# A change to a kernel

A Trainium2 kernel in Tile for eight cores. Each change is traced through the code before it is run; then its result is given, and at the end why.

## The inputs

From the reference program:

~~~python
kernel_name = 'mk_sandwich_d1_jaxref_r4_25b3a3'
~~~

The reference program's inputs, by name, type and shape, before any split over the cores:

~~~text
L0_attn_x: bfloat16 [16, 512, 256]
L0_attn_proj_local: bfloat16 [256, 256]
L0_attn_proj_global: bfloat16 [256, 256]
L0_attn_Wl_in: bfloat16 [768, 256]
L0_attn_bl_in: bfloat16 [768]
L0_attn_Wl_out: bfloat16 [256, 256]
L0_attn_bl_out: bfloat16 [256]
L0_attn_Wg_in: bfloat16 [768, 256]
L0_attn_bg_in: bfloat16 [768]
L0_attn_Wg_out: bfloat16 [256, 256]
L0_attn_bg_out: bfloat16 [256]
L0_attn_fusion_w: bfloat16 [2]
L0_attn_ln_gamma: bfloat16 [256]
L0_attn_ln_beta: bfloat16 [256]
L0_ffn_w_router: bfloat16 [256, 32]
L0_ffn_w_gate: bfloat16 [32, 256, 256]
L0_ffn_w_up: bfloat16 [32, 256, 256]
L0_ffn_w_down: bfloat16 [32, 256, 256]
~~~

## The kernel

This version passes the check below. Parts that the changes do not touch are left out, as marked.

~~~python
import numpy as np
import ml_dtypes
import concourse.bass as bass
from concourse import mybir
from concourse.libnrt import PhysicalAddress, get_dma_mask_from_physical, logical_to_physical_core_id
F32 = mybir.dt.float32
BF = mybir.dt.bfloat16
I32 = mybir.dt.int32
U32 = mybir.dt.uint32
ACT = mybir.ActivationFunctionType
OP = mybir.AluOpType
AX = mybir.AxisListType
GROUPS = [list(range(8))]
CAP = 320
SAFE = 76.0
PASS_MAX = 128.0
def input_shard_spec():
    ax = ("core_a", "core_b", "hbm")
    return {
        "L0_ffn_w_gate": (ax, None, None),
        "L0_ffn_w_up": (ax, None, None),
        "L0_ffn_w_down": (ax, None, None),
    }
def kernel(tc, ins, outs):
# ... lines 25 to 56 left out
    rows_d = [nc.dram_tensor(f"rows{w}", [256, 256], BF) for w in range(4)]
    TA = nc.dram_tensor("tokens_early", [6144, 256], BF)
    TB = nc.dram_tensor("tokens_late", [2048, 256], BF)
    Fl = nc.dram_tensor("f_local", [1280, 256], BF)
    Fa = nc.dram_tensor("f_all", [10240, 256], BF)
    FlB = nc.dram_tensor("f_local_late", [1536, 256], BF)
    FaB = nc.dram_tensor("f_all_late", [12288, 256], BF)
    with (
        tc.tile_pool(name="const", bufs=1) as cp,
        tc.tile_pool(name="work", bufs=2) as wp,
        tc.tile_pool(name="big", bufs=1) as bp,
        tc.tile_pool(name="pt", bufs=6) as ptp,
        tc.tile_pool(name="psS", bufs=2, space=bass.MemoryType.PSUM) as psS,
        tc.tile_pool(name="psO", bufs=2, space=bass.MemoryType.PSUM) as psO,
        tc.tile_pool(name="psM", bufs=1, space=bass.MemoryType.PSUM) as psM,
        tc.tile_pool(name="psQ", bufs=1, space=bass.MemoryType.PSUM) as psQ,
    ):
        def misc():
            return psM.tile([128, 512], F32, name="misc")
        def miscq():
            return psQ.tile([128, 512], F32, name="miscq")
        def miscb(shape):
            return psM.tile(shape, BF, name="misc")
        xs = cp.tile([128, 8, 256], BF, name="xs")
        xv = ins["L0_attn_x"].rearrange("b s d -> (b s) d").rearrange("(w r t p) d -> r p w t d", w=4, r=8, t=2, p=128)
        def load_x(w):
            nc.sync.dma_start(out=xs[:, 2 * w:2 * w + 2, :], in_=xv[bass.ds(pid, 1), :, w].rearrange("a p t d -> (a p) t d"))
        nc.scalar.preload_act_table_set("natural_log_exp_and_others")
        cbt = cp.tile([128, 1024], BF, name="cbt")
# ... lines 86 to 89 left out
        proj = [cp.tile([128, 2, 256], BF, name=f"proj{t}") for t in range(2)]
        win = [cp.tile([128, 6, 256], BF, name=f"win{t}") for t in range(2)]
        wout = [cp.tile([128, 2, 256], BF, name=f"wout{t}") for t in range(2)]
        binr = [cp.tile([1, 768], BF, name=f"binr{t}") for t in range(2)]
        bor = [cp.tile([1, 256], BF, name=f"bor{t}") for t in range(2)]
        def load_win(q, t):
            q.dma_start(out=win[t][:], in_=ins[f"L0_attn_W{names[t][0]}_in"].rearrange("(n p) j -> p n j", p=128))
        def load_proj(q, t):
            q.dma_start(out=proj[t][:], in_=ins[f"L0_attn_proj_{names[t]}"].rearrange("(i p) j -> p i j", p=128))
# ... lines 99 to 104 left out
        cft = cp.tile([128, 256], F32, name="cft")
        nc.gpsimd.dma_start(out=cft[:], in_=cf_d[:, :])
        fw = cp.tile([128, 2], BF, name="fw")
# ... lines 108 to 115 left out
        gam = cp.tile([128, 256], BF, name="gam")
        nc.gpsimd.dma_start(out=gam[:], in_=ins["L0_attn_ln_gamma"].rearrange("(o d) -> o d", o=1).to_broadcast([128, 256]))
        bet = cp.tile([128, 256], BF, name="bet")
        nc.gpsimd.dma_start(out=bet[:], in_=ins["L0_attn_ln_beta"].rearrange("(o d) -> o d", o=1).to_broadcast([128, 256]))
        wr = cp.tile([128, 2, 32], BF, name="wr")
        nc.sync.dma_start(out=wr[:], in_=ins["L0_ffn_w_router"].rearrange("(i p) e -> p i e", p=128))
        pct = cp.tile([128, 32], F32, name="pct")
        nc.sync.dma_start(out=pct[:], in_=pc_d[bass.ds(pid, 1)].rearrange("a p c -> (a p) c"))
        wg = cp.tile([128, 4, 2, 256], BF, name="wg")
        wu = cp.tile([128, 4, 2, 256], BF, name="wu")
        wd = cp.tile([128, 4, 2, 256], BF, name="wd")
        iotar = cp.tile([128, 128, 16], BF, name="iotar")
        ones = cp.tile([128, 128], BF, name="ones")
        nc.gpsimd.memset(ones[:], 1.0)
        onesf = cp.tile([1, 128], F32, name="onesf")
        nc.vector.memset(onesf[:], 1.0)
        land_t = cp.tile([128, 16640], BF, name="land")
        land = land_t[:, 0:16384]
        V = [land_t[:, 12288 + t * 2176:12288 + (t + 1) * 2176].rearrange("p (t h d) -> p t h d", t=8, h=16) for t in range(2)]
        Ve = cp.tile([128, 4, 16, 17], BF, name="Ve")
        for t in range(2):
            nc.gpsimd.memset(V[t][:, :, :, 16:17], 1.0)
        em1 = cp.tile([128, 2], F32, name="em1")
        zw = cp.tile([128, 512], BF, name="zw")
        nc.vector.memset(zw[:], 0.0)
        for _ in range(10):
            ps = psS.tile([128, 2, 512], F32, name="S")
            nc.tensor.matmul(ps[:, 0, :], lhsT=zw[:, 0:128], rhs=zw[:], start=True, stop=True, skip_group_check=True)
        def transp(dst, src, k=128):
            nc.tensor.transpose(dst, src, ident[0:k, 0:k])
        G = cp.tile([128, 10, 256], BF, name="G")
        hTe = cp.tile([128, 2, 1280], BF, name="hTe")
        aT = cp.tile([128, 2, 1280], BF, name="aT")
        ye = cp.tile([128, 4, 3, 256], BF, name="ye")
        def scratch(tile, off, shape):
            n = int(np.prod(shape))
            letters = "abc"[:len(shape)]
            flat = tile[:].rearrange("p x y -> p (x y)") if len(tile[:].shape) == 3 else tile[:].rearrange("p x y z -> p (x y z)")
            v = flat[:, off:off + n]
            if len(shape) == 1:
                return v
            return v.rearrange(f"p ({' '.join(letters)}) -> p {' '.join(letters)}", **{l: k for l, k in zip(letters, shape)})
        wf = [cp.tile([128, 2, 768], BF, name=f"wf{t}") for t in range(2)]
        wo_t = [cp.tile([128, 2, 256], BF, name=f"wo{t}") for t in range(2)]
        oTt = [cp.tile([128, 2, 256], BF, name=f"woT{t}") for t in range(2)]
        bcol = [cp.tile([128, 6], F32, name=f"bcol{t}") for t in range(2)]
        bvc = [cp.tile([128, 2], BF, name=f"bvc{t}") for t in range(2)]
        gmax = cp.tile([128, 2, 2], F32, name="gmax")
        def fold(ty):
            pT = scratch(hTe, 512 * ty, (2, 256))
            wT = scratch(ye, 1536 * ty, (2, 768))
            ps = psQ.tile([128, 2, 2, 128], BF, name="miscq")
# ... lines 168 to 171 left out
            ps = psS.tile([128, 2, 8, 128], BF, name="S")
# ... lines 173 to 184 left out
            for i in range(2):
                S = psS.tile([128, 2, 512], F32, name="S")
# ... lines 187 to 192 left out
        def bound(ty):
            bq = wp.tile([1, 256], BF, name="bq")
            nc.vector.tensor_scalar(out=bq[:], in0=binr[ty][:, 0:256], scalar1=0.25, scalar2=None, op0=OP.mult)
            pg = misc()
            for s in range(4):
                sl = slice(s * 128, (s + 1) * 128)
                for i in range(2):
                    nc.tensor.matmul(pg[:, sl], lhsT=wf[ty][:, i, sl], rhs=wf[ty][:, i, sl], start=(i == 0), stop=False, skip_group_check=True)
                br = bq[:, sl] if s < 2 else binr[ty][:, sl]
                nc.tensor.matmul(pg[:, sl], lhsT=br, rhs=br, start=False, stop=True, skip_group_check=True)
            yield
            gm = bp.tile([128, 4, 128], F32, name="gm")
            nc.vector.tensor_tensor(out=gm[:], in0=pg[:].rearrange("p (s d) -> p s d", s=4), in1=cbt[:, 640:768].unsqueeze(1).to_broadcast([128, 4, 128]), op=OP.mult)
            g4 = wp.tile([128, 4], F32, name="g4")
            nc.vector.tensor_reduce(out=g4[:], in_=gm[:], axis=AX.X, op=OP.add, apply_absolute_value=True)
            nc.vector.tensor_reduce(out=gmax[:, ty, :], in_=g4[:].rearrange("p (s c) -> p s c", s=2), axis=AX.X, op=OP.max)
        okc = cp.tile([128, 1], F32, name="okc")
        bad_i = cp.tile([1, 1], I32, name="bad_i")
        def bound_flag():
            g2 = wp.tile([128, 2], F32, name="g2")
            nc.vector.tensor_tensor(out=g2[:], in0=gmax[:, 0, :], in1=gmax[:, 1, :], op=OP.max)
            g2b = wp.tile([128, 2], BF, name="g2b")
            nc.vector.tensor_scalar(out=g2b[:], in0=g2[:], scalar1=1.01, scalar2=None, op0=OP.mult)
            pt = miscb([1, 2, 128])
            for s in range(2):
                transp(pt[:, s, :], g2b[:, s:s + 1])
            yield
            mq = wp.tile([1, 2], F32, name="mq")
            nc.vector.reduce_max(out=mq[:], in_=pt[:], axis=AX.X)
            pq = wp.tile([1, 2], F32, name="pq2")
            nc.vector.tensor_tensor(out=pq[:, 0:1], in0=mq[:, 0:1], in1=mq[:, 1:2], op=OP.mult)
            nc.vector.tensor_scalar(out=pq[:, 1:2], in0=pq[:, 0:1], scalar1=((SAFE - 1.0) / 257.0) ** 2, scalar2=None, op0=OP.is_le)
            nc.vector.tensor_scalar(out=bad_i[:], in0=pq[:, 1:2], scalar1=-1.0, scalar2=1.0, op0=OP.mult, op1=OP.add)
            po = misc()
            nc.tensor.matmul(po[:, 0:1], lhsT=onesf[:], rhs=pq[:, 1:2], start=True, stop=True)
            yield
            nc.vector.tensor_copy(out=okc[:], in_=po[:, 0:1])
            nc.vector.tensor_scalar(out=em1[:], in0=cft[:, 0:2], scalar1=okc[:], scalar2=None, op0=OP.mult)
        fbase = cp.tile([128, 8, 256], BF, name="fbase")
        b1_t = []
        def out_weights():
            fwf = wp.tile([128, 2], F32, name="fwf")
            fmx = wp.tile([128, 1], F32, name="fmx")
            nc.vector.reduce_max(out=fmx[:], in_=fw[:], axis=AX.X)
            nc.vector.tensor_scalar(out=fwf[:], in0=fw[:], scalar1=fmx[:], scalar2=None, op0=OP.subtract)
            fe = wp.tile([128, 2], F32, name="fe")
            fs = wp.tile([128, 1], F32, name="fs")
            nc.scalar.activation(out=fe[:], in_=fwf[:], func=ACT.Exp)
            nc.vector.reduce_sum(out=fs[:], in_=fe[:], axis=AX.X)
            nc.vector.reciprocal(out=fs[:], in_=fs[:])
            wsm = cp.tile([128, 2], F32, name="wsm")
            nc.vector.tensor_scalar(out=wsm[:], in0=fe[:], scalar1=fs[:], scalar2=None, op0=OP.mult)
            for ty in range(2):
                ps = miscb([128, 2, 2, 128])
                for j in range(2):
                    for n in range(2):
                        transp(ps[:, j, n, :], wout[ty][:, n, j * 128:(j + 1) * 128])
                yield
                nc.vector.tensor_scalar(out=oTt[ty][:].rearrange("p j (n d) -> p j n d", n=2), in0=ps[:], scalar1=wsm[:, ty:ty + 1], scalar2=None, op0=OP.mult)
                nc.vector.tensor_scalar(out=wo_t[ty][:], in0=oTt[ty][:], scalar1=okc[:], scalar2=None, op0=OP.mult)
            for ty in range(2):
                nc.vector.tensor_copy(out=bvc[ty][:], in_=bcol[ty][:, 4:6])
            ps = misc()
            for ty in range(2):
                for j in range(2):
                    nc.tensor.matmul(ps[0:1, 0:256], lhsT=bvc[ty][:, j:j + 1], rhs=oTt[ty][:, j, :], start=(ty == 0 and j == 0), stop=(ty == 1 and j == 1))
            yield
            b0 = wp.tile([1, 256], F32, name="b0")
            nc.vector.tensor_copy(out=b0[:], in_=ps[0:1, 0:256])
            for ty in range(2):
                nc.vector.scalar_tensor_tensor(out=b0[:], in0=bor[ty][:], scalar=wsm[0:1, ty:ty + 1], in1=b0[:], op0=OP.mult, op1=OP.add)
            brow = wp.tile([1, 256], BF, name="brow")
            nc.vector.tensor_copy(out=brow[:], in_=b0[:])
            ps = misc()
            nc.tensor.matmul(ps[:, 0:256], lhsT=ones[0:1, :], rhs=brow[:], start=True, stop=True)
            yield
            b1 = cp.tile([128, 256], BF, name="b1")
            nc.vector.tensor_copy(out=b1[:], in_=ps[:, 0:256])
            b1_t.append(b1)
            nc.gpsimd.tensor_copy(out=fbase[:], in_=b1[:].unsqueeze(1).to_broadcast([128, 8, 256]))
        def rsqrt_of(var_ap, n, nm, eps=1e-5):
            t = wp.tile([128, n], F32, name=nm + "e")
            r = wp.tile([128, n], F32, name=nm + "r")
            nc.scalar.activation(out=t[:], in_=var_ap, func=ACT.Ln, bias=cft[:, 3:4])
            nc.scalar.activation(out=r[:], in_=t[:], func=ACT.Exp, scale=-0.5)
            return r
        def stats2(srcs, nm):
            m = wp.tile([128, len(srcs), 2], F32, name="mv" + nm)
            for k, s in enumerate(srcs):
                st = wp.tile([128, 6], F32, name="st")
                nc.vector.bn_stats(out=st[:], in_=s)
                nc.vector.bn_aggr(out=m[:, k, :], in_=st[:])
            return m, rsqrt_of(m[:, :, 1], len(srcs), nm)
        QE = [land_t[:, t * 4096:(t + 1) * 4096].rearrange("p (c e n) -> p c e n", c=2, e=2) for t in range(2)]
        KT = [land_t[:, 8192 + t * 2048:8192 + (t + 1) * 2048].rearrange("p (c n) -> p c n", c=2) for t in range(2)]
        xn_t = {}
        def xstat(w):
            m, r = stats2([xs[:, 2 * w + k, :] for k in range(2)], "x")
            xn = cp.tile([128, 2, 256], BF, name=f"xn{w}")
            for k in range(2):
                nc.vector.tensor_scalar(out=xn[:, k, :], in0=xs[:, 2 * w + k, :], scalar1=m[:, k, 0:1], scalar2=r[:, k:k + 1], op0=OP.subtract, op1=OP.mult)
            xn_t[w] = xn
        def xln_t(w, ps=None):
            xn = xn_t[w]
            if ps is None:
                ps = psQ.tile([128, 2, 2, 128], BF, name="miscq")
            for c in range(2):
                for k in range(2):
                    transp(ps[:, c, k, :], xn[:, k, c * 128:(c + 1) * 128])
            return ps
        def xln_c(ps, act, xT=None):
            if xT is None:
                xT = wp.tile([128, 2, 256], BF, name="xT")[:]
            (nc.scalar.copy if act else nc.vector.tensor_copy)(out=xT.rearrange("p c (k d) -> p c k d", k=2), in_=ps[:])
            return xT
        def xln(w):
            return xln_c(xln_t(w), False)
        def proj_q(ty, xT, off):
            ps = miscq()
            for c in range(2):
                for i in range(2):
                    nc.tensor.matmul(ps[:, c * 256:(c + 1) * 256], lhsT=wf[ty][:, i, off + c * 128:off + (c + 1) * 128], rhs=xT[:, i, :], start=(i == 0), stop=(i == 1), skip_group_check=True)
            return ps
        def proj_v(ty, xT):
            ps = miscq()
            for k in range(2):
                for i in range(2):
                    nc.tensor.matmul(ps[:, k * 256:(k + 1) * 256], lhsT=xT[:, i, k * 128:(k + 1) * 128], rhs=wf[ty][:, i, 512:768], start=(i == 0), stop=(i == 1), skip_group_check=True)
            return ps
        def put_q(w, ty, ps):
            ws = slice(w * 256, (w + 1) * 256)
            qb = wp.tile([128, 2, 256], BF, name="qb")
            nc.vector.tensor_tensor(out=qb[:], in0=ps[:].rearrange("p (c d) -> p c d", c=2), in1=bcol[ty][:, 0:2].unsqueeze(2).to_broadcast([128, 2, 256]), op=OP.add)
            em = cft if w == 0 else em1
            for e in range(2):
                nc.vector.tensor_scalar(out=QE[ty][:, :, e, ws], in0=qb[:], scalar1=em[:, e:e + 1], scalar2=None, op0=OP.mult)
        def put_k(w, ty, ps):
            ws = slice(w * 256, (w + 1) * 256)
            for c in range(2):
                nc.scalar.activation(out=KT[ty][:, c, ws], in_=ps[:, c * 256:(c + 1) * 256], func=ACT.Identity, bias=bcol[ty][:, 2 + c:3 + c])
        def put_v(w, ty, ps):
            o = V[ty][:, 2 * w:2 * w + 2, :, 0:16]
            i = ps[:].rearrange("p (k h d) -> p k h d", k=2, h=16)
            if ty == 0:
                nc.vector.tensor_copy(out=o, in_=i)
            else:
                nc.scalar.copy(out=o, in_=i)
                nc.gpsimd.tensor_scalar(out=Ve[:, w], in0=V[1][:, 2 * w + 1], scalar1=float(np.e), scalar2=None, op0=OP.mult)
        def qkv(w):
            ps = xln_t(w)
            yield
            xT = xln_c(ps, True)
            yield
            ps = proj_q(0, xT, 0)
            yield
            put_q(w, 0, ps)
            ps = proj_q(0, xT, 256)
            yield
            put_k(w, 0, ps)
            yield
            ps = proj_v(0, xT)
            yield
            put_v(w, 0, ps)
            ps = proj_q(1, xT, 0)
            yield
            put_q(w, 1, ps)
            ps = proj_q(1, xT, 256)
            yield
            put_k(w, 1, ps)
            yield
            ps = proj_v(1, xT)
            yield
            put_v(w, 1, ps)
        def qkv_first(xT, ty):
            put_q(0, ty, proj_q(ty, xT, 0))
            put_k(0, ty, proj_q(ty, xT, 256))
            put_v(0, ty, proj_v(ty, xT))
        ON = cp.tile([128, 8, 2, 256], BF, name="ON")
        def normalize_g(po, g, c):
            pv = po[:].rearrange("p (f h) d -> p f h d", f=2)
            rc = wp.tile([128, 2, 8, 1], F32, name="rc")
            nc.vector.reciprocal(out=rc[:], in_=pv[:, :, :, 16:17])
            nc.vector.tensor_tensor(out=ON[:, 2 * g:2 * g + 2, 1, c * 128:(c + 1) * 128].rearrange("p f (h d) -> p f h d", h=8), in0=pv[:, :, :, 0:16], in1=rc[:].to_broadcast([128, 2, 8, 16]), op=OP.mult)
        def normalize(po, t, ty):
            rc = wp.tile([128, 16, 1], F32, name="rc")
            nc.vector.reciprocal(out=rc[:], in_=po[:, :, 16:17])
            nc.vector.tensor_tensor(out=ON[:, t, ty, :].rearrange("p (h d) -> p h d", h=16), in0=po[:, :, 0:16], in1=rc[:].to_broadcast([128, 16, 16]), op=OP.mult)
        def expo(S):
            P = ptp.tile([128, 2, 512], BF, name="P")
            nc.scalar.activation(out=P[:], in_=S[:], func=ACT.Exp)
            return P
        def local_unit(t, a):
            ts_ = slice(t * 128, (t + 1) * 128)
            S = psS.tile([128, 2, 512], F32, name="S")
            for c in range(2):
                for jj in range(2):
                    j = 2 * a + jj
                    pr = slice(32 * j, 32 * j + 32)
                    nc.tensor.matmul(S[:, jj, c * 256:(c + 1) * 256], lhsT=KT[0][pr, c, ts_], rhs=QE[0][pr, c, :, ts_], start=True, stop=True, skip_group_check=True)
            return expo(S)
        def local_mask(P):
            Pv = P[:].rearrange("p j (n q) -> p (j n) q", n=4)
            nc.vector.tensor_tensor(out=Pv, in0=Pv, in1=cbt[:, 512:640].unsqueeze(1).to_broadcast([128, 8, 128]), op=OP.mult)
        def local_pv(t, a, P, po):
            for jj in range(2):
                for c in range(2):
                    for e in range(2):
                        h = 8 * c + 2 * (2 * a + jj) + e
                        nc.tensor.matmul(po[:, h, :], lhsT=P[:, jj, c * 256 + e * 128:c * 256 + (e + 1) * 128], rhs=V[0][:, t, h, :], start=True, stop=True, skip_group_check=True)
        def global_unit(g, c, a, kt):
            qs = slice(g * 256, (g + 1) * 256)
            ks = slice(g * 256 + kt * 128, g * 256 + (kt + 1) * 128)
            S = psS.tile([128, 2, 512], F32, name="S")
            for jj in range(2):
                j = 2 * a + jj
                pr = slice(32 * j, 32 * j + 32)
                nc.tensor.matmul(S[:, jj, :], lhsT=KT[1][pr, c, ks], rhs=QE[1][pr, c, :, qs], start=True, stop=True, skip_group_check=True)
            P = expo(S)
            Pv = P[:].rearrange("p j (e h q) -> p (j e) h q", e=2, h=2)[:, :, kt, :]
            nc.gpsimd.tensor_tensor(out=Pv, in0=Pv, in1=cbt[:, 512:640].unsqueeze(1).to_broadcast([128, 4, 128]), op=OP.mult)
            return P
        def global_pv(g, c, a, Ps, po):
            for hf in range(2):
                for jj in range(2):
                    for e in range(2):
                        h = 8 * c + 2 * (2 * a + jj) + e
                        for kt in range(2):
                            vv = Ve[:, g, h, :] if (hf == 0 and kt == 1) else V[1][:, 2 * g + kt, h, :]
                            nc.tensor.matmul(po[:, hf * 8 + h - 8 * c, :], lhsT=Ps[kt][:, jj, e * 256 + hf * 128:e * 256 + (hf + 1) * 128], rhs=vv, start=(kt == 0), stop=(kt == 1), skip_group_check=True)
        def exact_attention():
# ... lines 423 to 428 left out
            for w in range(4):
                xT = xln_c(xln_t(w, miscb([128, 2, 2, 128])), False, scratch(aT, 0, (2, 256)))
                ONs = scratch(ye, 2048, (2, 2, 256))
                for ty in range(2):
                    ps = misc()
                    for c in range(2):
                        for i in range(2):
                            nc.tensor.matmul(ps[:, c * 256:(c + 1) * 256], lhsT=wf[ty][:, i, c * 128:(c + 1) * 128], rhs=xT[:, i, :], start=(i == 0), stop=(i == 1), skip_group_check=True)
                    qs_ = scratch(G, 512, (2, 256))
                    nc.vector.tensor_tensor(out=qs_, in0=ps[:].rearrange("p (c d) -> p c d", c=2), in1=bcol[ty][:, 0:2].unsqueeze(2).to_broadcast([128, 2, 256]), op=OP.add)
# ... lines 439 to 442 left out
                    for c in range(2):
                        for i in range(2):
                            nc.tensor.matmul(ps[:, c * 256:(c + 1) * 256], lhsT=wf[ty][:, i, 256 + c * 128:256 + (c + 1) * 128], rhs=xT[:, i, :], start=(i == 0), stop=(i == 1), skip_group_check=True)
                    kt_ = scratch(G, 1536, (2, 256))
                    nc.vector.tensor_tensor(out=kt_, in0=ps[:].rearrange("p (c d) -> p c d", c=2), in1=bcol[ty][:, 2:4].unsqueeze(2).to_broadcast([128, 2, 256]), op=OP.add)
                    ps = misc()
                    for k in range(2):
                        for i in range(2):
                            nc.tensor.matmul(ps[:, k * 256:(k + 1) * 256], lhsT=xT[:, i, k * 128:(k + 1) * 128], rhs=wf[ty][:, i, 512:768], start=(i == 0), stop=(i == 1), skip_group_check=True)
                    v_ = scratch(G, 1024, (2, 256))
                    nc.vector.tensor_copy(out=v_, in_=ps[:].rearrange("p (k d) -> p k d", k=2))
                    for qt in range(2):
                        kts = [qt] if ty == 0 else [0, 1]
                        k0, n = kts[0] * 128, 128 * len(kts)
                        for c in range(2):
                            for a in range(2):
                                S = psS.tile([128, 2, 512], F32, name="S")
# ... lines 460 to 468 left out
                                nmx = bp.tile([128, 2, 2], F32, name="nmx")
                                nc.vector.tensor_reduce(out=nmx[:], in_=Sv[:, :, :, 0:n], axis=AX.X, op=OP.max, negate=True)
                                sums = bp.tile([128, 4], F32, name="sums_")
# ... lines 472 to 478 left out
                                PT = scratch(hTe, 0, (4, 2, 128))
# ... lines 480 to 485 left out
                                rcs = bp.tile([128, 4], F32, name="rcs")
# ... lines 487 to 500 left out
        x1a = cp.tile([128, 8, 256], F32, name="x1a")
        ha = cp.tile([128, 8, 256], BF, name="ha")
        gate = cp.tile([128, 8], F32, name="gate")
        shift = cp.tile([128, 8], F32, name="shift")
        idf = cp.tile([128, 8], F32, name="idf")
        idsf = cp.tile([128, 4, 16], BF, name="idsf")
        every_t, idb_t, last = {}, {}, {}
        def post(w):
            t0 = 2 * w
            def pm(shape, dt):
                return (psM if w < 3 else psS).tile(shape, dt, name="misc" if w < 3 else "S")
            ps = pm([128, 2, 4, 128], BF)
            for k in range(2):
                for ty in range(2):
                    for c in range(2):
                        transp(ps[:, k, ty * 2 + c, :], ON[:, t0 + k, ty, c * 128:(c + 1) * 128])
            yield
            OT = bp.tile([128, 2, 4, 128], BF, name="OT")
            nc.vector.tensor_copy(out=OT[:], in_=ps[:])
            f = pm([128, 512], F32)
            for k in range(2):
                fk = f[:, k * 256:(k + 1) * 256]
                for ty in range(2):
                    for c in range(2):
                        nc.tensor.matmul(fk, lhsT=OT[:, k, ty * 2 + c, :], rhs=wo_t[ty][:, c, :], start=(ty == 0 and c == 0), stop=False, skip_group_check=True)
                nc.tensor.matmul(fk, lhsT=ident, rhs=fbase[:, t0 + k, :], start=False, stop=True, skip_group_check=True)
            yield
            m, r = stats2([f[:, k * 256:(k + 1) * 256] for k in range(2)], "lnA")
            z2 = bp.tile([128, 2, 256], F32, name="z2")
            z3 = wp.tile([128, 2, 256], BF, name="z3")
            for k in range(2):
                nc.vector.scalar_tensor_tensor(out=z2[:, k, :], in0=f[:, k * 256:(k + 1) * 256], scalar=m[:, k, 0:1], in1=gam[:], op0=OP.subtract, op1=OP.mult)
            yield
            for k in range(2):
                nc.vector.scalar_tensor_tensor(out=z3[:, k, :], in0=z2[:, k, :], scalar=r[:, k:k + 1], in1=bet[:], op0=OP.mult, op1=OP.add)
            yield
            m, r = stats2([z3[:, k, :] for k in range(2)], "lnB")
            yield
            nc.vector.scalar_tensor_tensor(out=shift[:, t0:t0 + 2], in0=m[:, :, 0], scalar=-1.0, in1=r[:], op0=OP.mult, op1=OP.mult)
            for k in range(2):
                nc.vector.scalar_tensor_tensor(out=x1a[:, t0 + k, :], in0=z3[:, k, :], scalar=r[:, k:k + 1], in1=xs[:, t0 + k, :], op0=OP.mult, op1=OP.add)
            yield
            m, r = stats2([x1a[:, t0 + k, :] for k in range(2)], "lnC")
            yield
            for k in range(2):
                nc.vector.tensor_scalar(out=ha[:, t0 + k, :], in0=x1a[:, t0 + k, :], scalar1=m[:, k, 0:1], scalar2=r[:, k:k + 1], op0=OP.subtract, op1=OP.mult)
            nc.sync.dma_start(out=rows_d[w][:, :].rearrange("(t p) d -> p t d", p=128), in_=ha[:, t0:t0 + 2, :])
            ps = pm([128, 2, 2, 128], BF)
            for k in range(2):
                for c in range(2):
                    transp(ps[:, k, c, :], ha[:, t0 + k, c * 128:(c + 1) * 128])
            hT = wp.tile([128, 2, 2, 128], BF, name="hTr")
            yield
            nc.scalar.copy(out=hT[:], in_=ps[:])
            lg = pm([128, 512], F32)
            for k in range(2):
                for c in range(2):
                    nc.tensor.matmul(lg[:, k * 32:k * 32 + 32], lhsT=hT[:, k, c, :], rhs=wr[:, c, :], start=(c == 0), stop=(c == 1), skip_group_check=True)
            yield
            ls = wp.tile([128, 2, 32], F32, name="ls")
            nc.vector.tensor_copy(out=ls[:], in_=lg[:, 0:64].rearrange("p (k e) -> p k e", k=2))
            mx = wp.tile([128, 2, 8], F32, name="mx")
            mi = wp.tile([128, 2, 8], U32, name="mi")
            for k in range(2):
                nc.vector.max(out=mx[:, k, :], in_=ls[:, k, :])
                nc.vector.max_index(out=mi[:, k, :], in_max=mx[:, k, :], in_values=ls[:, k, :])
            idb = cp.tile([128, 2], BF, name=f"idb{w}")
            nc.vector.tensor_copy(out=idb[:], in_=mi[:, :, 0])
            pi = pm([2, 128], BF)
            transp(pi[:], idb[:])
            yield
            mine = wp.tile([2, 128], BF, name="mine")
            nc.vector.tensor_copy(out=mine[:], in_=pi[:])
            every = cp.tile([2, 8, 128], BF, name=f"every{w}")
# ... lines 575 to 584 left out
            nm = wp.tile([128, 2], F32, name="nm")
            nc.vector.tensor_scalar(out=nm[:], in0=mx[:, :, 0], scalar1=-1.0, scalar2=None, op0=OP.mult)
            ex = bp.tile([128, 2, 32], F32, name="ex")
            se = wp.tile([128, 2], F32, name="se")
            for k in range(2):
                last["act"] = nc.scalar.activation(out=ex[:, k, :], in_=ls[:, k, :], func=ACT.Exp, bias=nm[:, k:k + 1], accum_out=se[:, k:k + 1])
            nc.vector.reciprocal(out=gate[:, t0:t0 + 2], in_=se[:])
        cum4 = cp.tile([128, 4], F32, name="cum4")
        gacc = cp.tile([128, 2, 10], F32, name="gacc")
        def step_ids(w):
            nc.vector.tensor_copy(out=idf[:, 2 * w:2 * w + 2], in_=idb_t[w][:])
            pe = psQ.tile([128, 8, 2], BF, name="miscq")
            for r8 in range(8):
                transp(pe[:, r8, :], every_t[w][:, r8, :], k=2)
            nc.vector.tensor_copy(out=idsf[:, w, :].rearrange("p (r t) -> p r t", r=8), in_=pe[:])
            oh = wp.tile([128, 16, 4], BF, name="oh4")
            nc.vector.tensor_tensor(out=oh[:], in0=idsf[:, w, :].unsqueeze(2).to_broadcast([128, 16, 4]), in1=pct[:, 0:4].unsqueeze(1).to_broadcast([128, 16, 4]), op=OP.is_equal)
            return oh
        def ranks(oh, ppv, base):
            nc.tensor.matmul(ppv, lhsT=incl, rhs=oh[:], start=True, stop=False, skip_group_check=True)
            if base is not None:
                nc.tensor.matmul(ppv, lhsT=ones[:], rhs=base[:].unsqueeze(1).to_broadcast([128, 16, 4]), start=False, stop=False, skip_group_check=True)
            for t in range(15):
                nc.tensor.matmul(ppv[:, t + 1:16, :], lhsT=ones[:], rhs=oh[:, t:t + 1, :].to_broadcast([128, 15 - t, 4]), start=False, stop=(t == 14), skip_group_check=True)
        def one_hot(lof):
            A = bp.tile([128, 128, 16], BF, name="A")
            for q in range(4):
                qs4 = slice(32 * q, 32 * q + 32)
                nc.vector.tensor_tensor(out=A[:, qs4, :], in0=lof.unsqueeze(1).to_broadcast([128, 32, 16]), in1=iotar[:, qs4, :], op=OP.is_equal)
            return A
        def counts_bf():
            cbf = wp.tile([128, 4], BF, name="cbf")
            nc.vector.tensor_copy(out=cbf[:], in_=cum4[:])
            return cbf
        def route_own(w):
# ... lines 620 to 623 left out
            sm = wp.tile([128, 4], F32, name="sm4")
# ... lines 625 to 629 left out
            v = wp.tile([128, 16, 4], F32, name="v4")
            nc.vector.scalar_tensor_tensor(out=v[:], in0=ppv, scalar=float(CAP), in1=oh[:], op0=OP.is_le, op1=OP.mult)
            s4 = wp.tile([128, 16, 4], F32, name="s4")
            nc.vector.tensor_tensor(out=s4[:], in0=ppv, in1=cft[:, 52:56].unsqueeze(1).to_broadcast([128, 16, 4]), op=OP.add)
            nc.vector.tensor_tensor(out=s4[:], in0=s4[:], in1=v[:], op=OP.mult)
            zs = wp.tile([128, 16], F32, name="zs")
            nc.vector.reduce_sum(out=zs[:], in_=s4[:], axis=AX.X)
            si = wp.tile([128, 16], I32, name="si")
            nc.vector.tensor_scalar(out=si[:], in0=zs[:], scalar1=-5000.0, scalar2=None, op0=OP.add)
            hi = wp.tile([128, 16], I32, name="hi")
            nc.vector.tensor_scalar(out=hi[:], in0=si[:], scalar1=7, scalar2=None, op0=OP.arith_shift_right)
            lo = wp.tile([128, 16], I32, name="lo")
            nc.vector.tensor_scalar(out=lo[:], in0=si[:], scalar1=127, scalar2=None, op0=OP.bitwise_and)
            lof = wp.tile([128, 16], BF, name="lof")
            nc.vector.tensor_copy(out=lof[:], in_=lo[:])
            hif = wp.tile([128, 16], F32, name="hif")
            nc.vector.tensor_copy(out=hif[:], in_=hi[:])
            A = one_hot(lof[:])
            m1 = bp.tile([128, 16, 10], F32, name="m1")
            nc.vector.tensor_tensor(out=m1[:], in0=hif[:].unsqueeze(2).to_broadcast([128, 16, 10]), in1=cft[:, 40:50].unsqueeze(1).to_broadcast([128, 16, 10]), op=OP.is_equal)
            VV = bp.tile([128, 16, 2, 10], BF, name="VV")
# ... lines 651 to 660 left out
        def to_index(src, n, nm):
            gi = cp.tile([128, n], F32, name="gi" + nm)
            gidx = cp.tile([128, n], I32, name="gidx" + nm)
            nc.vector.scalar_tensor_tensor(out=gi[:], in0=src[:, 0, :], scalar=128.0, in1=src[:, 1, :], op0=OP.mult, op1=OP.add)
            nc.vector.tensor_copy(out=gidx[:], in_=gi[:])
            return gidx
        zl = cp.tile([128, 16], F32, name="zl")
        VL = cp.tile([128, 16, 2, 4], BF, name="VL")
        def route_late():
# ... lines 670 to 676 left out
            rem = wp.tile([128, 4], F32, name="rem4")
            nc.vector.tensor_scalar(out=rem[:], in0=pc4, scalar1=-1.0, scalar2=float(CAP), op0=OP.mult, op1=OP.add)
            v = wp.tile([128, 16, 4], F32, name="v4")
            nc.vector.tensor_tensor(out=v[:], in0=ppv, in1=rem[:].unsqueeze(1).to_broadcast([128, 16, 4]), op=OP.is_le)
            s4 = wp.tile([128, 16, 4], F32, name="s4")
# ... lines 682 to 686 left out
        def late_index(j):
            lof = wp.tile([128, 16], BF, name="lof")
            nc.vector.tensor_scalar(out=lof[:], in0=zl[:], scalar1=-1.0 - 128.0 * j, scalar2=None, op0=OP.add)
            A = one_hot(lof[:])
            pM = miscq()
            pMv = pM[:, 0:8].rearrange("p (a b) -> p a b", a=2)
            for t in range(16):
                nc.tensor.matmul(pMv, lhsT=A[:, :, t], rhs=VL[:, t, :, :], start=(t == 0), stop=(t == 15), skip_group_check=True)
            gl = wp.tile([128, 2, 4], F32, name="gl")
            nc.vector.tensor_copy(out=gl[:], in_=pMv)
            return to_index(gl, 4, f"l{j}")
        ohs = cp.tile([128, 4, 32, 16], BF, name="ohs")
        pctb = cp.tile([128, 16], BF, name="pctb")
        nc.gpsimd.tensor_copy(out=pctb[:], in_=pct[:, 16:32])
        sidx = cp.tile([128, 8], I32, name="sidx")
        bad2_i = cp.tile([1, 1], I32, name="bad2_i")
        def route_home(w):
            oh = ohs[:, w]
            nc.vector.tensor_tensor(out=oh, in0=idsf[:, w, :].unsqueeze(1).to_broadcast([128, 32, 16]), in1=iotar[:, 0:32, :], op=OP.is_equal)
            om = bp.tile([128, 32, 16], BF, name="om")
            nc.vector.tensor_tensor(out=om[:], in0=oh, in1=pctb[:].unsqueeze(1).to_broadcast([128, 32, 16]), op=OP.mult)
            io = idf[:, 2 * w:2 * w + 2]
            oho = wp.tile([128, 2, 32], BF, name="oho")
# ... lines 710 to 725 left out
            pr = bp.tile([128, 2, 32], F32, name="pr")
            nc.vector.tensor_tensor(out=pr[:], in0=ppv, in1=oho[:], op=OP.mult)
            po = wp.tile([128, 2], F32, name="posv")
            nc.vector.reduce_sum(out=po[:], in_=pr[:], axis=AX.X)
            ii = wp.tile([128, 2], I32, name="ii")
            nc.vector.tensor_copy(out=ii[:], in_=io)
            i3 = wp.tile([128, 2], I32, name="i3")
            nc.vector.tensor_scalar(out=i3[:], in0=ii[:], scalar1=3, scalar2=None, op0=OP.bitwise_and)
            i4 = wp.tile([128, 2], I32, name="i4")
            nc.vector.tensor_scalar(out=i4[:], in0=ii[:], scalar1=2, scalar2=None, op0=OP.arith_shift_right)
            n = CAP if w < 3 else 128
            f3 = wp.tile([128, 2], F32, name="f3")
            nc.vector.tensor_scalar(out=f3[:], in0=i3[:], scalar1=8.0 * n, scalar2=(-1.0 if w < 3 else 0.0), op0=OP.mult, op1=OP.add)
            f4 = wp.tile([128, 2], F32, name="f4")
            nc.vector.scalar_tensor_tensor(out=f4[:], in0=i4[:], scalar=float(n), in1=f3[:], op0=OP.mult, op1=OP.add)
            tot = po
            if w == 3:
                cn = wp.tile([128, 64], F32, name="cn")
                nc.vector.tensor_copy(out=cn[:], in_=pp[:, 64:128])
                nc.vector.tensor_tensor(out=pr[:], in0=oho[:], in1=cn[:, 0:32].unsqueeze(1).to_broadcast([128, 2, 32]), op=OP.mult)
                cc_ = wp.tile([128, 2], F32, name="cc_")
                nc.vector.reduce_sum(out=cc_[:], in_=pr[:], axis=AX.X)
                tot = wp.tile([128, 2], F32, name="tot")
                nc.vector.tensor_tensor(out=tot[:], in0=cc_[:], in1=po[:], op=OP.add)
                rm = wp.tile([1, 32], F32, name="rm")
                nc.vector.tensor_scalar(out=rm[:], in0=cn[0:1, 0:32], scalar1=-1.0, scalar2=float(CAP), op0=OP.mult, op1=OP.add)
                nc.vector.tensor_tensor(out=rm[:], in0=rm[:], in1=cn[0:1, 32:64], op=OP.min)
                mxn = wp.tile([1, 1], F32, name="mxn")
                nc.vector.reduce_max(out=mxn[:], in_=rm[:], axis=AX.X)
                nc.vector.tensor_scalar(out=bad2_i[:], in0=mxn[:], scalar1=PASS_MAX, scalar2=None, op0=OP.is_gt)
                r1 = wp.tile([128, 2], I32, name="r1")
                nc.vector.tensor_scalar(out=r1[:], in0=po[:], scalar1=-1.0, scalar2=None, op0=OP.add)
                rj = wp.tile([128, 2], I32, name="rj")
                nc.vector.tensor_scalar(out=rj[:], in0=r1[:], scalar1=7, scalar2=None, op0=OP.arith_shift_right)
                rl = wp.tile([128, 2], I32, name="rl")
# ... lines 761 to 765 left out
            rej = wp.tile([128, 2], F32, name="rej")
            nc.vector.tensor_scalar(out=rej[:], in0=tot[:], scalar1=float(CAP), scalar2=100000.0, op0=OP.is_gt, op1=OP.mult)
            nc.vector.tensor_tensor(out=sidx[:, 2 * w:2 * w + 2], in0=f4[:], in1=rej[:], op=OP.add)
        def early_pass(gidx):
            done = 0
            def gather(b):
                nc.gpsimd.indirect_dma_start(out=G[:, b, :], out_offset=None, in_=TA[:, :], in_offset=bass.IndirectOffsetOnAxis(ap=gidx[:, b:b + 1], axis=0))
                ps = miscb([128, 2, 128])
                for c in range(2):
                    transp(ps[:, c, :], G[:, b, c * 128:(c + 1) * 128])
                nc.scalar.copy(out=hTe[:, :, b * 128:(b + 1) * 128], in_=ps[:])
            def ffn(e):
                es = slice(e * CAP, (e + 1) * CAP)
                for f in range(2):
                    S = psS.tile([128, 2, 512], F32, name="S")
# ... lines 781 to 783 left out
                    sg = wp.tile([128, CAP], BF, name="sg")
                    nc.scalar.activation(out=sg[:], in_=S[:, 0, 0:CAP], func=ACT.Silu)
                    nc.vector.tensor_tensor(out=aT[:, f, es], in0=sg[:], in1=S[:, 1, 0:CAP], op=OP.mult)
                for j in range(3):
                    n = min(128, CAP - j * 128)
                    py = psO.tile([128, 256], F32, name="po")
# ... lines 790 to 808 left out
        GL = scratch(win[0], 0, (4, 256))
# ... lines 810 to 812 left out
        def late_pass(j):
            gidx = late_index(j)
            fas = [FaB[j * 4096 + e * 1024:j * 4096 + (e + 1) * 1024, :].rearrange("a b -> (a b)") for e in range(4)]
            with tc.collective(replica_groups=GROUPS, shared_outs=fas, sems=4) as fcc:
                for e in range(4):
# ... lines 818 to 823 left out
                    S = psS.tile([128, 2, 512], F32, name="S")
# ... lines 825 to 828 left out
                    sg = wp.tile([128, 256], BF, name="sgl")
                    nc.scalar.activation(out=sg[:], in_=S[:, 0, 0:256], func=ACT.Silu)
                    nc.vector.tensor_tensor(out=aL[:, :, es], in0=sg[:].rearrange("p (f n) -> p f n", f=2), in1=S[:, 1, 0:256].rearrange("p (f n) -> p f n", f=2), op=OP.mult)
                    py = psO.tile([128, 256], F32, name="po")
# ... lines 833 to 839 left out
        ob = cp.tile([128, 8, 256], BF, name="ob")
        def home(t):
            src, n = (Fa, 10240) if t < 6 else (FaB, 12288)
            nc.gpsimd.indirect_dma_start(out=yg[:, t, :], out_offset=None, in_=src[:, :], in_offset=bass.IndirectOffsetOnAxis(ap=sidx[:, t:t + 1], axis=0), bounds_check=n - 1, oob_is_err=False)
        def finalize(t):
            h2 = wp.tile([128, 256], F32, name="h2")
            nc.vector.scalar_tensor_tensor(out=h2[:], in0=yg[:, t, :], scalar=gate[:, t:t + 1], in1=ha[:, t, :], op0=OP.mult, op1=OP.add)
            m, r = stats2([h2[:]], "lnE")
            o2 = wp.tile([128, 256], F32, name="o2")
            nb = wp.tile([128, 1], F32, name="nb")
            nc.vector.scalar_tensor_tensor(out=nb[:], in0=m[:, 0, 0:1], scalar=r[:], in1=shift[:, t:t + 1], op0=OP.mult, op1=OP.subtract)
            nc.vector.tensor_scalar(out=o2[:], in0=h2[:], scalar1=r[:], scalar2=nb[:], op0=OP.mult, op1=OP.subtract)
            nc.vector.tensor_tensor(out=ob[:, t, :], in0=o2[:], in1=x1a[:, t, :], op=OP.add)
        outv = out.rearrange("b s d -> (b s) d").rearrange("(w r t p) d -> w p r t d", w=4, r=8, t=2, p=128)
        landv = land.rearrange("p (w r t d) -> p w r t d", w=4, r=8, t=2)
        def send(cc, w):
            nc.scalar.dma_start(out=outv[w][:, 0], in_=ob[:, 2 * w:2 * w + 2, :])
        def exchange(cc, ws):
            for arm in tc.SwitchCoreId([mybir.EngineType.Pool]):
                rank = arm.logical % 8
                phys = [logical_to_physical_core_id(arm.logical - rank + r, arm.pa.node_id, trn_type="TRN2") for r in range(8)]
# ... lines 861 to 877 left out
        yg = cp.tile([128, 8, 256], BF, name="yg")
        for t, n in ((wg, "gate"), (wu, "up"), (wd, "down")):
            nc.sync.dma_start(out=t[:], in_=ins[f"L0_ffn_w_{n}"].rearrange("e (i p) f -> p e i f", p=128))
        nc.sync.dma_start(out=iotar[:].rearrange("p s t -> p (s t)"), in_=io_d[:, :])
        nc.gpsimd.memset(yg[:], 0.0)
        def guard():
            for _ in bound(0):
                yield
            for _ in bound(1):
                yield
            yield from bound_flag()
            yield from out_weights()
        units = []
        for w in range(4):
            for c in range(2):
                for a in range(2):
                    units += [("l", w, 2 * w + c, a), ("g", w, c, a, 0), ("g", w, c, a, 1)]
        Ps, pv_done, st = {}, {}, {}
        def flush(k):
            u, P = units[k], Ps.pop(k)
            if u[0] == "l":
                if u[3] == 0:
                    st["po"] = psO.tile([128, 16, 17], F32, name="po")
                po = st["po"]
                local_pv(u[2], u[3], P, po)
                return (lambda: normalize(po, u[2], 0)) if u[3] == 1 else None
            _, w, c, a, kt = u
            if kt == 0:
                st["P0"] = P
                return None
            if a == 0:
                st["pog"] = psO.tile([128, 16, 17], F32, name="po")
            po = st["pog"]
            global_pv(w, c, a, [st["P0"], P], po)
            return (lambda: normalize_g(po, w, c)) if a == 1 else None
        LAG = 3
        active = []
        start = {0: [guard()], 1: [qkv(1)], 11: [qkv(2)], 23: [qkv(3)], 15: [post(0)], 27: [post(1)], 39: [post(2)]}
        def slot(k, norm):
            if k < 48:
                u = units[k]
                Ps[k] = local_unit(u[2], u[3]) if u[0] == "l" else global_unit(*u[1:])
            if 0 < k <= 48 and units[k - 1][0] == "l":
                local_mask(Ps[k - 1])
            if norm:
                norm()
            norm = flush(k - LAG) if k >= LAG else None
            active.extend(start.get(k, []))
            for g in list(active):
                if next(g, "end") == "end":
                    active.remove(g)
            return norm
        ordered = {mybir.EngineType.PE, mybir.EngineType.Activation, mybir.EngineType.DVE}
        norm = None
        with tc.manual_schedule(engines=ordered):
            for k in range(15):
                norm = slot(k, norm)
        bad = nc.values_load(bad_i[:], min_val=0, max_val=1)
        with tc.If(bad == 1):
            exact_attention()
        with tc.manual_schedule(engines=ordered):
            for k in range(15, 48 + LAG):
                norm = slot(k, norm)
            norm()
        for g in active:
            for _ in g:
                pass
        for _ in post(3):
            pass
        with tc.issue_after(last["act"].ins):
# ... lines 948 to 980 left out
~~~

## The check

Each version is built for the chip and then run in the instruction-level simulator with its race detector on. The run must end, and the outputs must be finite and agree with the reference within bounds. A version can fail by a data race, a semaphore race, a deadlock, NaN or inf, wrong values, a read of memory that it has not written, or a refusal by the build. The simulator fills memory that was never written with NaN and refuses most reads of bytes that still belong to an earlier tile. Tile gives a tile its slot at its first write; tiles of one tag take their slots in the order in which the code first writes them, while other ready work may be reordered; a deadlock over slots is found when the kernel is built.

## Change 1, to the kernel above

~~~diff
--- before.py
+++ after.py
@@ -339,30 +339,27 @@
                 nc.scalar.copy(out=o, in_=i)
                 nc.gpsimd.tensor_scalar(out=Ve[:, w], in0=V[1][:, 2 * w + 1], scalar1=float(np.e), scalar2=None, op0=OP.mult)
         def qkv(w):
+            yield
             ps = xln_t(w)
             yield
             xT = xln_c(ps, True)
             yield
-            ps = proj_q(0, xT, 0)
-            yield
-            put_q(w, 0, ps)
-            ps = proj_q(0, xT, 256)
-            yield
-            put_k(w, 0, ps)
-            yield
-            ps = proj_v(0, xT)
-            yield
-            put_v(w, 0, ps)
-            ps = proj_q(1, xT, 0)
-            yield
-            put_q(w, 1, ps)
-            ps = proj_q(1, xT, 256)
-            yield
-            put_k(w, 1, ps)
-            yield
-            ps = proj_v(1, xT)
-            yield
-            put_v(w, 1, ps)
+            yield
+            for ty in range(2):
+                yield
+                ps = proj_q(ty, xT, 0)
+                yield
+                put_q(w, ty, ps)
+                yield
+                ps = proj_q(ty, xT, 256)
+                yield
+                put_k(w, ty, ps)
+                yield
+                yield
+                yield
+                ps = proj_v(ty, xT)
+                yield
+                put_v(w, ty, ps)
         def qkv_first(xT, ty):
             put_q(0, ty, proj_q(ty, xT, 0))
             put_k(0, ty, proj_q(ty, xT, 256))
@@ -506,6 +503,7 @@
         idsf = cp.tile([128, 4, 16], BF, name="idsf")
         every_t, idb_t, last = {}, {}, {}
         def post(w):
+            yield
             t0 = 2 * w
             def pm(shape, dt):
                 return (psM if w < 3 else psS).tile(shape, dt, name="misc" if w < 3 else "S")
@@ -517,6 +515,9 @@
             yield
             OT = bp.tile([128, 2, 4, 128], BF, name="OT")
             nc.vector.tensor_copy(out=OT[:], in_=ps[:])
+            yield
+            yield
+            yield
             f = pm([128, 512], F32)
             for k in range(2):
                 fk = f[:, k * 256:(k + 1) * 256]
@@ -531,20 +532,24 @@
             for k in range(2):
                 nc.vector.scalar_tensor_tensor(out=z2[:, k, :], in0=f[:, k * 256:(k + 1) * 256], scalar=m[:, k, 0:1], in1=gam[:], op0=OP.subtract, op1=OP.mult)
             yield
+            yield
             for k in range(2):
                 nc.vector.scalar_tensor_tensor(out=z3[:, k, :], in0=z2[:, k, :], scalar=r[:, k:k + 1], in1=bet[:], op0=OP.mult, op1=OP.add)
-            yield
             m, r = stats2([z3[:, k, :] for k in range(2)], "lnB")
             yield
+            yield
             nc.vector.scalar_tensor_tensor(out=shift[:, t0:t0 + 2], in0=m[:, :, 0], scalar=-1.0, in1=r[:], op0=OP.mult, op1=OP.mult)
             for k in range(2):
                 nc.vector.scalar_tensor_tensor(out=x1a[:, t0 + k, :], in0=z3[:, k, :], scalar=r[:, k:k + 1], in1=xs[:, t0 + k, :], op0=OP.mult, op1=OP.add)
-            yield
             m, r = stats2([x1a[:, t0 + k, :] for k in range(2)], "lnC")
+            yield
             yield
             for k in range(2):
                 nc.vector.tensor_scalar(out=ha[:, t0 + k, :], in0=x1a[:, t0 + k, :], scalar1=m[:, k, 0:1], scalar2=r[:, k:k + 1], op0=OP.subtract, op1=OP.mult)
             nc.sync.dma_start(out=rows_d[w][:, :].rearrange("(t p) d -> p t d", p=128), in_=ha[:, t0:t0 + 2, :])
+            yield
+            yield
+            yield
             ps = pm([128, 2, 2, 128], BF)
             for k in range(2):
                 for c in range(2):
@@ -552,6 +557,9 @@
             hT = wp.tile([128, 2, 2, 128], BF, name="hTr")
             yield
             nc.scalar.copy(out=hT[:], in_=ps[:])
+            yield
+            yield
+            yield
             lg = pm([128, 512], F32)
             for k in range(2):
                 for c in range(2):
@@ -566,6 +574,9 @@
                 nc.vector.max_index(out=mi[:, k, :], in_max=mx[:, k, :], in_values=ls[:, k, :])
             idb = cp.tile([128, 2], BF, name=f"idb{w}")
             nc.vector.tensor_copy(out=idb[:], in_=mi[:, :, 0])
+            yield
+            yield
+            yield
             pi = pm([2, 128], BF)
             transp(pi[:], idb[:])
             yield
@@ -881,12 +892,17 @@
         nc.sync.dma_start(out=iotar[:].rearrange("p s t -> p (s t)"), in_=io_d[:, :])
         nc.gpsimd.memset(yg[:], 0.0)
         def guard():
-            for _ in bound(0):
-                yield
-            for _ in bound(1):
-                yield
-            yield from bound_flag()
-            yield from out_weights()
+            def parts():
+                yield from bound(0)
+                yield
+                yield from bound(1)
+                yield
+                yield from bound_flag()
+                yield from out_weights()
+            yield
+            for _ in parts():
+                yield
+                yield
         units = []
         for w in range(4):
             for c in range(2):
@@ -912,8 +928,13 @@
             return (lambda: normalize_g(po, w, c)) if a == 1 else None
         LAG = 3
         active = []
-        start = {0: [guard()], 1: [qkv(1)], 11: [qkv(2)], 23: [qkv(3)], 15: [post(0)], 27: [post(1)], 39: [post(2)]}
+        start = {0: [guard()], 3: [qkv(1)], 13: [qkv(2)], 24: [qkv(3)], 15: [post(0)], 27: [post(1)], 39: [post(2)]}
+        def resume():
+            for g in list(active):
+                if next(g, "end") == "end":
+                    active.remove(g)
         def slot(k, norm):
+            active.extend(start.get(k, []))
             if k < 48:
                 u = units[k]
                 Ps[k] = local_unit(u[2], u[3]) if u[0] == "l" else global_unit(*u[1:])
@@ -921,13 +942,11 @@
                 local_mask(Ps[k - 1])
             if norm:
                 norm()
+            resume()
             norm = flush(k - LAG) if k >= LAG else None
-            active.extend(start.get(k, []))
-            for g in list(active):
-                if next(g, "end") == "end":
-                    active.remove(g)
+            resume()
             return norm
-        ordered = {mybir.EngineType.PE, mybir.EngineType.Activation, mybir.EngineType.DVE}
+        ordered = {mybir.EngineType.PE, mybir.EngineType.DVE}
         norm = None
         with tc.manual_schedule(engines=ordered):
             for k in range(15):
~~~

### Trace

1. The hunks, in order.
 - `qkv`: the ten steps become a loop over `ty` with more empty yields. It touches `miscq` (psQ, one slot), `xT`, `qb`, QE, KT, V, Ve, and through `put_q` it reads `em1`.
 - `post`: empty yields are added, and two yields move past `stats2`. It touches `misc` (psM, one slot; psS for w = 3), OT, z2, z3, x1a, ha, hT and idb.
 - `guard`: the work moves into `parts()`, one leading yield is added, and each part step is followed by two yields. It touches `misc`, gmax, bad_i, okc, em1, wo_t and fbase.
 - `start`: qkv moves from slots 1, 11, 23 to 3, 13, 24.
 - `slot`: `active` is extended at the top, and `resume()` runs twice, before and after `flush`.
 - `ordered`: Activation leaves the set; PE and DVE stay.

2. Resume numbering. A generator started at slot s gets resume n at slot s + (n-1)//2. Odd n falls in the first `resume()` (call it a) and even n in the second (b). Within one call, `list(active)` keeps insertion order, so guard precedes qkv(1).

3. Guard by hand, s = 0.
 - n=1 (0a) ends at the leading yield.
 - n=2 (0b): `bound(0)` matmuls. n=3 is the second yield of the loop body.
 - n=4 (1b): the rest of `bound(0)`, which writes gmax[:, 0], then the yield in `parts`.
 - n=6 (2b): `bound(1)` matmuls. n=8 (3b): gmax[:, 1].
 - n=10 (4b): g2, g2b and the two transposes of `bound_flag`.
 - n=12 (5b): mq, pq, `bad_i`, and the matmul into po.
 - n=14 (6b): `nc.vector.tensor_copy(out=okc[:], ...)`, then `nc.vector.tensor_scalar(out=em1[:], in0=cft[:, 0:2], scalar1=okc[:], ...)`, then the start of `out_weights`.
 - n=16, 18, 20, 22: the rest, ending with `fbase` at 10b.

4. Is `bad_i` ready for `nc.values_load(bad_i[:], ...)`, traced after slot 14? It is written at 5b. `wo_t[1]` comes at n=18 (8b) and `fbase` at 10b, both before post(0) at slot 15. The slower guard still finishes in time for the If and for post.

5. qkv(1) by hand, s = 3.
 - n=1 (3a): the new leading yield.
 - n=2 (3b): `xln_t`. n=3 (4a): `xln_c`, then the retained yield.
 - n=4 (4b): the added yield. n=5 (5a): the yield at the loop head.
 - n=6 (5b): `proj_q(0, xT, 0)`.
 - n=7 (6a): `put_q(1, 0, ps)`.
 - n=8 (6b): `proj_q(0, xT, 256)`. n=9 (7a): put_k. n=10 and n=11 are empty. n=12 (8b): proj_v. n=13 (9a): put_v.
 - n=14 to n=21 repeat this for ty = 1, with put_q at 10a, put_k at 11a and put_v at 13a.

6. Is `em1` written before put_q(1, 0)? `put_q` has `em = cft if w == 0 else em1`, so w = 1 takes `scalar1=em1[:, e:e + 1]`. The read is traced at 6a and the write at 6b. At 6a guard is on n=13, its idle second yield, so being first in `active` does not help.
 Between 6a and 6b slot 6 only calls `flush(3)`, which writes nothing in `em1`.

7. Could another line have filled `em1` earlier? The tile is made by `em1 = cp.tile([128, 2], F32, name="em1")` with no memset beside it, unlike `zw` or `onesf`. The only printed write is the one in `bound_flag`. The omitted parts of `fold` are not visible; its printed part does not name `em1`.
 The old schedule confirms the dependence. Old guard reached em1 at slot 4: bound(0) at 0, bound(1) at 1, transposes at 2, po at 3. Old qkv(1) reached put_q at slot 4 as well, and guard ran first in that single loop. The margin was list order alone, and doubled steps now turn it negative by half a slot.

8. Can scheduling rescue it? Tile derives dependencies from accesses in traced order, so a read traced before the only write gets no read-after-write edge; the later write instead waits for the read. Both instructions are on DVE, which is in `ordered`, so traced order is kept there. The read therefore meets `em1` with no earlier write on every schedule. Since a tile takes its slot at its first write, `em1` has not even been given one by a write at that point.

9. Later qkv reads, briefly. qkv(2) at 13 does put_q at 16a and qkv(3) at 24 at 27a, both long after 6b. Unit 12 reads QE[0] and KT[0] of window 1, put at 6a and 7a. Unit 13 reads QE[1] and KT[1], put at 10a and 11a. Their put_v ends at 13a, 23a and 34a. The first flush that calls `global_pv` in each of these windows (units 14, 26, 38) comes at slots 17, 29 and 41. The single `miscq` slot is free between them: qkv(1) ends at 13a and qkv(2) first writes at 13b; qkv(2) ends at 23a, before 24.

10. post: does it see normalised ON? For w = 0 the last unit is 11, flushed at slot 14, and `norm()` runs in slot 15 ahead of `resume()`. post(0) transposes at n=2 (15b), after it. The same holds at 27 and 39. A post takes 25 resumes, so post(0) ends at 27a and post(1) first takes `misc` at 27b. post(2) still has one resume left after slot 50 and the `for g in active` loop drains it. These close.

11. Activation out of `ordered`: its instructions keep tracked data dependencies and may only be placed differently. The readers of P, KT and xT are traced after their writers, so no printed line loses an edge by it.

12. Weighing. The single fault met is the read of `em1` at 6a ahead of its first write at 6b. It is certain on every schedule and comes before any value reaches an output. With NaN in unwritten memory, QE[0] of window 1 would be poisoned next, but the unwritten read itself is met first. The forecast is a failure by reading memory not yet written; a refusal at build over the unplaced tile is the nearest alternative.

Verdict before the run: it reads memory that it has not written, or goes out of bounds (chance of passing: 4 in 100).

### Result

The version read memory that it had not written, or went out of bounds.

~~~text
concourse.bass_interp.WorkerFailure: Worker process crashed during simulation: 1 (exit code 1), 2 (exit code 1), 3 (exit code 1), 4 (exit code 1), 5 (exit code 1), 6 (exit code 1), 7 (exit code 1), 8 (exit code 1)
Worker 1 raised RuntimeError: Attempt to read data for sbuf tensor em1_177 (id: 32) accessed memory that's uninitialized
(The other workers' errors are in this exception's `raised`, and on stderr.)
~~~

## Trying a fix

Step 6 found this fault: the message's `em1_177` is the `em1` that `put_q(1, 0, ps)` reads at 6a, half a slot before guard's write. The repair must trace that write first. Dropping guard's added leading `yield` suffices, leaving qkv's slots and `miscq` handovers unchanged.

~~~diff
--- before.py
+++ after.py
@@ -900,5 +900,4 @@
                 yield from bound_flag()
                 yield from out_weights()
-            yield
             for _ in parts():
                 yield
~~~

Every part of guard moves one resume earlier. The `em1` write becomes n=13, traced at 6a, and guard precedes qkv(1) in `active`, so DVE writes before `put_q` reads. The margin is list order alone, as in the old kernel. `bad_i` comes at 5a and `fbase` at 10a, before their readers. The `misc` order is unchanged. What remains is a fault hidden until now, perhaps from Activation leaving `ordered` or from left-out lines. Chance of passing: 85 in 100.

The patched version passed the check.

The pass confirms the cause, and the patch cures it; the patched version was not run on a chip. It gives up only the idle leading `yield` of `guard`, and no order beyond the trace's is added. Delaying qkv(1) to slot 4 would also put the write first by count, but qkv(2) would then first write the single `miscq` slot at 13b, traced before `put_v` reads the earlier tile at 14a; moving its start as well would keep that handover.

## Why change 1 failed

The rule that decides is the check's: most reads of memory that was never written are refused, and this read of `em1` by `tensor_scalar` is one of them. It comes from the check's text and the message. Before the change these lines were protected only by place: both steps fell in slot 4, and `guard` stood first in `active`. By the code a chip would be harmed: window 1's queries for ty = 0 would be scaled by leftover bytes (not run).

The trace in hindsight. The forecast was right. Steps 3, 5 and 6 decided it, and their resume numbers recount correctly; step 7's account of the old order, slot 4 for both, also holds.

Step 1 is false in "the ten steps become a loop": the old `qkv` has ten yields and eleven segments, and the loop replaces the last nine. Nothing rests on it.

Step 10's "25 resumes" counts the printed yields of `post`; it rests on the left-out part after `every` holding none. Step 8's remark that `em1` has no slot yet applies the check's slot rule, and nothing rests on it. The result settles step 12's doubt, because the build placed `em1` and the simulator refused the read. The patched version keeps the starts of `qkv` and `post` and leaves Activation out of `ordered`, and its run raised nothing on the points closed in steps 9 to 11. Guard's numbers in step 3 each fall by one resume there.

To carry over. When generators are stretched with extra yields and restarted at other slots, recount the resumes of each shared tile's writes and of the reads that need them, including the order inside one slot.
